# A change to a kernel

A Trainium2 kernel in raw Bass. Each change is traced through the code before it is run; then its result is given, and at the end why.

## The inputs

From the reference program:

~~~python
kernel_name = 'mk_cond_resid_d4_seqx_r2_4bebe5'
~~~

The reference program's inputs, by name, type and shape:

~~~text
x: float32 [32, 128, 2048]
cond_128: float32 [32, 128]
fside_S_0: float32 [128]
L0_cond_W0: float32 [128, 128]
L0_cond_b0: float32 [128]
L0_cond_W1: float32 [128, 128]
L0_cond_b1: float32 [128]
L0_cond_W2: float32 [128, 8]
L0_cond_b2: float32 [8]
L0_cond_weight: float32 [8, 128, 128, 1]
L0_cond_bias_k: float32 [8, 128]
L1_cond_weight: float32 [128, 32, 9]
L1_cond_c_weight: float32 [128, 128]
L2_cond_W0: float32 [128, 128]
L2_cond_b0: float32 [128]
L2_cond_W1: float32 [128, 128]
L2_cond_b1: float32 [128]
L2_cond_W2: float32 [128, 8]
L2_cond_b2: float32 [8]
L2_cond_weight: float32 [8, 128, 128, 1]
L2_cond_bias_k: float32 [8, 128]
L3_cond_W0: float32 [128, 128]
L3_cond_b0: float32 [128]
L3_cond_W1: float32 [128, 128]
L3_cond_b1: float32 [128]
L3_cond_W2: float32 [128, 8]
L3_cond_b2: float32 [8]
L3_cond_weight: float32 [8, 128, 128, 1]
L3_cond_bias_k: float32 [8, 128]
~~~

## The kernel

This version passes the check below. Parts that the changes do not touch are left out, as marked.

~~~python
import itertools
from contextlib import ExitStack
import concourse.bass as bass
from concourse import mybir
F32 = mybir.dt.float32
F32R = mybir.dt.float32r
ALU = mybir.AluOpType
ACT = mybir.ActivationFunctionType
AX_X = mybir.AxisListType.X
P = 128
B = 32
L = 2048
K = 8
PH = 4
G = 4
CG = P // G
T = L // PH
TAPS = 9
SHIFTS = 3
TAPMATS = SHIFTS * PH
NL = 3
OG = 16
NOG = P // OG
HO = OG // 2
HALF_ROWS = P // 2
ROUND = 2
ROUNDS = NOG // ROUND
MIXES = NL * ROUNDS
DMA = 16
PAIR = 2
QUAD = 4
HALVES = 2
PER = PH // HALVES
YBUFS = 4
CONV_A = 18
LAG = 3
LAST_WAIT = 5
# ... lines 38 to 41 left out
N_ONES = N_B2 + K
NB = NL * B
NET_COLS = N_ONES + NB
def half_rows(h):
    return slice(HALF_ROWS * h, HALF_ROWS * (h + 1))
def rows(g):
    return slice(CG * g, CG * (g + 1))
def wait(eng, semaphore, value):
    if value > 0:
        eng.wait_ge(semaphore, value)
def cond_resid_kernel(nc, x, net, consts, mix, bias, conv, c_weight, w3, out):
    with ExitStack() as ctx:
        def sb(name, shape, dt=F32):
            return ctx.enter_context(nc.sbuf_tensor(name, shape, dt))
        def sem(name):
            return ctx.enter_context(nc.semaphore(name))
        def two(name, shape, dt=F32):
            return [sb(f"{name}{j}", shape, dt) for j in range(2)]
        x_sb = two("x_sb", [P, G, T])
        x_hi = two("x_hi", [P, PER, T], F32R)
# ... lines 62 to 71 left out
        a0_rep = sb("a0_rep", [P, 2, G, PAIR, P])
# ... lines 73 to 81 left out
        eye_sb, diagonal_sb = consts_sb[:, 0:P], consts_sb[:, P:P + OG]
        mask_sb = consts_sb[:, P + OG:P + OG + HO]
        fside_sb, eye32_sb = consts_sb[:, P + OG + HO:P + OG + HO + G], consts_sb[:, P + OG + HO + G:]
        a0_dram = nc.dram_tensor("a0_pairs", [B // PAIR, P, PAIR * P], F32).ap()
        m_dram = nc.dram_tensor("m_pairs", [B // PAIR, P, PAIR * P], F32).ap()
        conv_f = sb("conv_f", [P, TAPMATS, P])
        cw_sb = sb("cw_sb", [P, G, P])
        bias_sb = sb("bias_sb", [K, NL, P])
        att3_sb = sb("att3_sb", [P, B])
        hid0 = sb("hid0", [P, NL, B])
        hid1 = sb("hid1", [P, NL, B])
        lmax = sb("lmax", [NB, 1])
        lsub = sb("lsub", [NB, K])
        lexp = sb("lexp", [NB, K])
        lsum = sb("lsum", [NB, 1])
        linv = sb("linv", [NB, 1])
        exps = sb("exps", [NB, 2, K, HO])
        inverses = sb("inverses", [NB, NB])
        att_hi = sb("att_hi", [P, NL, B], F32R)
        att_t = sb("att_t", [K, NL, B])
        c2_att = sb("c2_att", [P, NOG, B])
        def by_og(flat, at):
            return flat[:, at:at + NOG * P].rearrange("p (g m) -> p g m", g=NOG)
        m_flat = m_all[:].rearrange("p n m -> p (n m)")
        mix_f = [by_og(m_flat, NOG * P * n) for n in range(NL)]
        mix_diagonal = [m_flat[:, NOG * P * n:NOG * P * n + NOG * (P + OG)].rearrange(
            "p (g m) -> p g m", g=NOG)[:, :, 0:OG] for n in range(NL)]
        bias2_rows = by_og(a0_rep[:].rearrange("p s g k m -> p (s g k m)"), NOG * P)[0:K]
        rep_flat = m_rep[:].rearrange("p s g k m -> p (s g k m)")
        net_sb = rep_flat[:, 0:NET_COLS]
        w3_sb = by_og(rep_flat, NOG * P)
        x2_flat = [[b[:].rearrange("p g t -> p (g t)") for b in pair] for pair in (x2_hi, x2_lo)]
        mix_parts = [[by_og(x2_flat[half][n // 2], NOG * P * (n % 2)) for half in range(2)] for n in range(NL)]
        def by_batch(flat, at):
            return flat[:, at:at + B * HO].rearrange("p (b o) -> p b o", b=B)
        spread = [[by_batch(b[:].rearrange("p j m -> p (j m)"), 0) for b in (conv_hi, conv_lo)]]
        spread += [[by_batch(x2_flat[half][1], NOG * P + B * HO * n) for half in range(2)] for n in range(NL - 1)]
# ... lines 119 to 125 left out
        def banks(name, n):
            return ctx.enter_context(nc.psum_tensor(name, [P, n, T], F32))
        cv_ps = banks("cv_ps", G)
        aux_ps = banks("aux_ps", G)
        net_loaded = sem("net_loaded")
        net2_loaded = sem("net2_loaded")
        consts_loaded = sem("consts_loaded")
        mix_loaded = [sem(f"mix_loaded{n}") for n in range(NL)]
        bias_loaded = sem("bias_loaded")
        conv_loaded = sem("conv_loaded")
        e_loaded = sem("e_loaded")
        x_loaded = [sem(f"x_loaded{j}") for j in range(2)]
        x_first = [sem(f"x_first{j}") for j in range(2)]
        a0_rep_loaded = [sem(f"a0_rep_loaded{j}") for j in range(2)]
        m_rep_loaded = [sem(f"m_rep_loaded{j}") for j in range(2)]
        stored = [sem(f"stored{j}") for j in range(YBUFS)]
# ... lines 142 to 149 left out
        exp_done = sem("exp_done")
        exps_ready = sem("exps_ready")
        linv_made = sem("linv_made")
        inverses_made = sem("inverses_made")
        att_made = sem("att_made")
        att_split = sem("att_split")
        att3_ready = sem("att3_ready")
        att_t_made = sem("att_t_made")
        att_t_ready = sem("att_t_ready")
        spread_hi = [sem(f"spread_hi{n}") for n in range(NL)]
        spread_lo = [sem(f"spread_lo{n}") for n in range(NL)]
        mix_split = [sem(f"mix_split{n}") for n in range(NL)]
        mix_made = sem("mix_made")
        mix_eyed = [sem(f"mix_eyed{n}") for n in range(NL)]
        mix_out_v = sem("mix_out_v")
        mix_out_a = sem("mix_out_a")
        c_made = sem("c_made")
        bias_out = sem("bias_out")
        c2_att_ready = sem("c2_att_ready")
        e_made = sem("e_made")
# ... lines 170 to 176 left out
        x_hi_done = sem("x_hi_done")
        x_lo_done = sem("x_lo_done")
        l0_done = sem("l0_done")
        x1_hi_done = sem("x1_hi_done")
# ... lines 181 to 188 left out
        RING = len(prep_ps)
        MIX_RING = 3
        def mix_bank(n, half):
            return (*prep_ps, aux_ps[:, 2, :], aux_ps[:, 3, :])[2 * (n % MIX_RING) + half]
        def mix_columns(n, half):
            layer, j = n // ROUNDS, ROUND * OG * (n % ROUNDS)
            to = a0_all if layer == 0 else a23_all[layer - 1]
            return to[:, :, j:j + ROUND * OG].rearrange("p b (g h o) -> p h g b o", g=ROUND, h=2)[:, half]
        h_ps = [[cv_ps[:, h, 0:B]] + [aux_ps[:, 2 * h + n, 0:B] for n in range(NL - 1)] for h in range(2)]
        logits_ps = cv_ps[:, 2, 0:K]
        d_ps = aux_ps[:, 1, 128:128 + G * B].rearrange("p (g n) -> p g n", g=G)
        c2_ps = aux_ps[:, 3, 256:256 + NOG * B].rearrange("p (g n) -> p g n", g=NOG)
        c0_ps = aux_ps[:, 1, 256:256 + B]
        att_ps = aux_ps[:, 0, 0:NB].rearrange("p (n b) -> p n b", b=B)
        att_lo_ps = aux_ps[:, 0, 128:128 + NB].rearrange("p (n b) -> p n b", b=B)
        att_t_ps = aux_ps[0:K, 1, 0:NB].rearrange("k (n b) -> k n b", b=B)
        QUAD_RING = RING - 1
        e_ps = prep_ps[QUAD_RING][:, 0:B]
        block = ctx.enter_context(nc.Block())
        @block.sync
        def _(sp):
            def load_half(n, h):
                sp.dma_start(x_sb[n % 2][:, PER * h:PER * (h + 1)],
                             x[n, :, PER * h:PER * (h + 1), :]).then_inc(x_first[h], DMA)
            def load(n):
                wait(sp, x_lo_done, HALVES * (n - 1))
                sp.dma_start(x_sb[n % 2][:], x[n]).then_inc(x_loaded[n % 2], DMA)
            def save(src, scratch, first, last, saved):
                sp.dma_start(scratch[first:last].rearrange("q p x -> p q x"),
                             src[:, PAIR * first:PAIR * last, :].rearrange("p (q n) m -> p q (n m)",
                                                                           n=PAIR)).then_inc(saved, DMA)
            def replicate(scratch, dst, loaded, pair, phases):
                for p in phases:
                    sp.dma_start(dst[rows(p), pair % 2].rearrange("c g n m -> c g (n m)"),
                                 scratch[pair].rearrange("(g c) x -> c g x", g=G)).then_inc(loaded[pair % 2], DMA)
            def replicate_a0(pair, phases):
                if pair < B // PAIR:
                    sp.wait_ge(a0_saved[min(pair, 1)], DMA)
                    wait(sp, a0_split, 2 * PAIR * (pair - 1))
                    replicate(a0_dram, a0_rep, a0_rep_loaded, pair, phases)
            def replicate_m(pair, phases):
                if pair < B // PAIR:
                    sp.wait_ge(m_saved[min(PAIR * pair // QUAD, 1)], DMA)
                    wait(sp, m_split, 2 * PAIR * (pair - 1))
                    replicate(m_dram, m_rep, m_rep_loaded, pair, phases)
            def store_last(p):
                k = HALVES * (B - 1) + p // PER
                if p % 2 == 0:
                    sp.wait_ge(y_out, PH * (B - 1) + p // 2 + 1)
                else:
                    sp.wait_ge(last_out, p // 2 + 1)
                sp.dma_start(out[B - 1, :, p, :], y_all[:, k % YBUFS, p % PER]).then_inc(stored[k % YBUFS], DMA)
            def store(n, h):
                k = HALVES * n + h
                sp.wait_ge(y_out, PH * n + PER * (h + 1))
                sp.dma_start(out[n, :, PER * h:PER * (h + 1), :], y_all[:, k % YBUFS]).then_inc(stored[k % YBUFS], DMA)
            sp.dma_start(net_sb[:, :N_W1], net[:, :N_W1]).then_inc(net_loaded, DMA)
            sp.dma_start(net_sb[:, N_W1:], net[:, N_W1:]).then_inc(net2_loaded, DMA)
            sp.dma_start(mix_f[0], mix[:, 0]).then_inc(mix_loaded[0], DMA)
            sp.dma_start(consts_sb[:], consts).then_inc(consts_loaded, DMA)
            for n in range(1, NL):
                sp.dma_start(mix_f[n], mix[:, n]).then_inc(mix_loaded[n], DMA)
            sp.dma_start(cw_sb[:], c_weight).then_inc(bias_loaded, DMA)
            sp.dma_start(bias_sb[:], bias[:, :NL * P].rearrange("k (n m) -> k n m", n=NL)).then_inc(bias_loaded, DMA)
            load_half(0, 0)
            load_half(0, 1)
            sp.dma_start(conv_f[:], conv).then_inc(conv_loaded, DMA)
            sp.dma_start(bias2_rows, bias[:, NL * P:].rearrange("k (g m) -> k g m", g=NOG)).then_inc(e_loaded, DMA)
            sp.dma_start(w3_sb, w3).then_inc(e_loaded, DMA)
            load(1)
            sp.wait_ge(mix_out_v, ROUNDS)
            sp.wait_ge(mix_out_a, ROUNDS)
            save(a0_all, a0_dram, 0, 1, a0_saved[0])
            replicate_a0(0, range(PH))
            save(a0_all, a0_dram, 1, B // PAIR, a0_saved[1])
            load(2)
            sp.wait_ge(c_made, 1)
            replicate_a0(1, range(PH))
            sp.wait_ge(m_out, 1)
            save(m_all, m_dram, 0, QUAD // PAIR, m_saved[0])
            sp.wait_ge(e_made, 1)
            sp.wait_ge(bias_out, 2)
            replicate_m(0, range(PH))
            load(3)
            sp.wait_ge(m_out, B // QUAD)
            save(m_all, m_dram, QUAD // PAIR, B // PAIR, m_saved[1])
            for n in range(B):
# ... lines 276 to 289 left out
        def _(pe):
            def hidden(layer, n):
                pe.wait_ge(net2_loaded if layer else net_loaded, DMA)
                if layer:
                    pe.wait_ge(gelus[0], n + 1)
                w, a = (w1_sb[:, n, :], hid0[:, n, :]) if layer else (w0_sb[:, n, :], cond_sb)
                pe.matmul(h_ps[layer][n], w, a, start=True, stop=True).then_inc(h_made[layer], 1)
            def logits():
                pe.matmul(logits_ps[0:NB], ones_sb, b2_sb, start=True, stop=False, skip_group_check=True)
                for n in range(NL):
                    pe.wait_ge(gelus[1], n + 1)
                    mm = pe.matmul(logits_ps[rows(n)], hid1[:, n, :], w2_sb[:, n, :], start=False, stop=True,
                                   skip_group_check=True)
                mm.then_inc(logits_made, 1)
            def attention():
                pe.wait_ge(exps_ready, 1)
                pe.wait_ge(inverses_made, 1)
                pe.matmul(att_ps.rearrange("p n b -> p (n b)"), exps[:].rearrange("q h k o -> q (h k o)"),
                          inverses[:], start=True, stop=True).then_inc(att_made, 1)
                pe.matmul(att_t_ps.rearrange("k n b -> k (n b)"), lexp[:], inverses[:], start=True,
                          stop=True).then_inc(att_t_made, 1)
            def warm(n):
                for _ in range(n):
                    pe.matmul(prep_ps[RING - 1][:, 0:P], w0_sb[:, 0, :], w0_sb[:, 1, :], start=True, stop=True)
            def bias_d():
                pe.wait_ge(bias_loaded, 2 * DMA)
                pe.wait_ge(att_t_ready, 1)
                for g in range(G):
                    pe.matmul(d_ps[:, g, :], cw_sb[:, g, :], cond_sb, start=True, stop=True)
            def mixture(n):
                layer, j = n // ROUNDS, n % ROUNDS
                wait(pe, mix_out_v, n + 1 - MIX_RING)
                wait(pe, mix_out_a, n + 1 - MIX_RING)
                (w_hi, w_lo), (a_hi, a_lo) = mix_parts[layer], spread[layer]
                for k, (w, a) in enumerate(((w_hi, a_hi), (w_lo, a_hi), (w_hi, a_lo))):
                    if j == 0:
                        pe.wait_ge(mix_split[layer], min(k, 1) + 1)
                        pe.wait_ge((spread_hi, spread_lo)[k // 2][layer], 1)
                    for i in range(ROUND):
                        for h in range(2):
                            mm = pe.matmul(mix_bank(n, h)[:, B * HO * i:B * HO * (i + 1)],
                                           w[half_rows(h), ROUND * j + i, :],
                                           a[half_rows(h)].rearrange("p b o -> p (b o)"), start=(k == 0 and i == 0),
                                           stop=(k == 2), skip_group_check=True)
                mm.then_inc(mix_made, 1)
            def quad_product(m):
                if m == 0:
                    pe.wait_ge(mix_out_v, MIXES)
                    pe.wait_ge(mix_out_a, MIXES)
                wait(pe, m_out, m + 1 - QUAD_RING)
                for k in range(QUAD):
                    n = QUAD * m + k
                    mm = pe.matmul(prep_ps[m % QUAD_RING][:, P * k:P * (k + 1)], a23_all[0][:, n, :],
                                   a23_all[1][:, n, :], start=True, stop=True)
                mm.then_inc(m_made, 1)
            def bias_0():
                pe.matmul(c0_ps, bias_sb[:, 0, :], att_t[:, 0, :], start=True, stop=True)
            def bias_2(groups):
                pe.wait_ge(e_loaded, 2 * DMA)
                for g in groups:
                    mm = pe.matmul(c2_ps[:, g, :], bias2_rows[:, g, :], att_t[:, 1, :], start=True, stop=True)
                return mm
            def bias_e(groups):
                if 0 in groups:
                    pe.wait_ge(c2_att_ready, 1)
                    for n in range(1, NL):
                        pe.matmul(e_ps, bias_sb[:, n, :], att_t[:, n, :], start=(n == 1), stop=False)
                for g in groups:
                    mm = pe.matmul(e_ps, w3_sb[:, g, :], c2_att[:, g, :], start=False, stop=(g == NOG - 1))
                return mm
            def layer0_steps(n, p):
                if n == 0 and p == 0:
                    pe.wait_ge(spread_lo[NL - 1], 1)
                    pe.wait_ge(att_t_ready, 1)
                    pe.wait_ge(c2_att_ready, 1)
                    pe.wait_ge(bias_out, 2)
                pe.wait_ge(a0_split, 2 * (n + 1))
                wait(pe, y_out, PH * (n - 3) + p + 1)
                i, steps = 0, 3 * G
                for g in range(G):
                    h = g // PER
                    if g % PER == 0:
                        pe.wait_ge(x_lo_done, HALVES * n + h + 1)
                    for w, a in ((a0_hi, x_hi), (a0_lo, x_hi), (a0_hi, x_lo)):
                        mm = pe.matmul(aux_ps[:, p, :], w[n % 2][rows(p), g, :], a[h][rows(p), g % PER, :],
                                       start=(i == 0), stop=(i == steps - 1))
                        i += 1
                        if i == steps:
                            mm.then_inc(l0_done, 1)
                        yield
# ... lines 380 to 397 left out
            def out_bank(n, p):
                return (cv_ps if n == B - 1 else aux_ps)[:, p, :]
# ... lines 400 to 415 left out
            def lane(g):
                for _ in range(LAG * g):
                    yield
                for n in range(B - 1):
                    yield from layer0_steps(n + 1, g)
                    conv = conv_steps(n, g)
                    if 0 < n < B - 2:
                        yield from itertools.islice(conv, CONV_A)
                        yield from out_steps(n - 1, g)
                    yield from conv
                yield from out_steps(B - 3, g)
                yield from conv_steps(B - 1, g)
                yield from out_steps(B - 2, g)
                for _ in range(LAST_WAIT - LAG * g):
                    yield
                yield from out_steps(B - 1, g)
            def in_turn(quads):
                while sum([next(q, True) is None for q in quads]):
                    pass
            for n in range(NL):
                hidden(0, n)
            for n in range(NL):
                hidden(1, n)
            logits()
            warm(4)
            attention()
            for n in range(MIXES):
                mixture(n)
            bias_d()
            bias_0()
            quad_product(0)
            bias_2(range(0, 4))
            quad_product(1)
            bias_2(range(4, NOG)).then_inc(c_made, 1)
            quad_product(2)
            quad_product(3)
            in_turn([layer0_steps(0, p) for p in range(PH)])
            quad_product(4)
            bias_e(range(0, 4))
            quad_product(5)
            bias_e(range(4, NOG)).then_inc(e_made, 1)
            quad_product(6)
            quad_product(7)
            in_turn([lane(g) for g in range(G)])
        @block.scalar
        def _(act):
            def gelu(layer, n):
                bias, to = ((b0_sb, hid0), (b1_sb, hid1))[layer]
                act.wait_ge(h_made[layer], n + 1)
                nc.scalar.activation(to[:, n, :], h_ps[layer][n], ACT.Gelu, bias=bias[:, n:n + 1]).then_inc(gelus[layer], 1)
            def mix_evacuate(n):
                act.wait_ge(mix_made, n + 1)
                nc.scalar.activation(mix_columns(n, 1),
                                     mix_bank(n, 1).rearrange("p (g b o) -> p g b o", g=ROUND, b=B),
                                     ACT.Identity).then_inc(mix_out_a, 1)
            for layer in range(2):
                for n in range(NL):
                    gelu(layer, n)
            act.wait_ge(logits_less_max, 1)
            nc.scalar.activation(lexp[:], lsub[:], ACT.Exp).then_inc(exp_done, 1)
            act.wait_ge(exp_done, 1)
            nc.scalar.activation(exps[:], lexp[:].unsqueeze(1).unsqueeze(3).to_broadcast([NB, 2, K, HO]),
                                 ACT.Identity).then_inc(exps_ready, 1)
            act.wait_ge(consts_loaded, DMA)
            act.wait_ge(linv_made, 1)
            nc.scalar.activation(inverses[:], eye_sb[0:NB, 0:NB], ACT.Identity,
                                 scale=linv[:]).then_inc(inverses_made, 1)
            def split_x_hi(h):
                act.wait_ge(x_first[h], DMA)
                nc.scalar.activation(x_hi[h][:], x_sb[0][:, PER * h:PER * (h + 1)], ACT.Identity).then_inc(x_hi_done, 1)
            def split_mix_hi(n):
                act.wait_ge(mix_eyed[n], 1)
                nc.scalar.activation(mix_parts[n][0], mix_f[n], ACT.Identity).then_inc(mix_split[n], 1)
            def x1_out(n):
                for p in range(PH):
                    act.wait_ge(l0_done, PH * n + p + 1)
                    nc.scalar.activation(x1_hi[n % 2][:, p, 1:T + 1], aux_ps[:, p, :], ACT.Identity,
                                         bias=c0_all[:, n:n + 1]).then_inc(x1_hi_done, 1)
            def x2_out(n):
                for g in range(G):
                    act.wait_ge(conv_done, PH * n + g + 1)
                    nc.scalar.activation(x2_hi[n % 2][:, g, :], cv_ps[:, g, :], ACT.Identity,
                                         bias=d_all[:, n, g:g + 1]).then_inc(x2_hi_done, 1)
            def evacuate_y(n, phases=range(PH)):
                for p in phases:
                    k = HALVES * n + p // PER
                    if p % PER == 0:
                        wait(act, stored[k % YBUFS], DMA * (k // YBUFS))
                    act.wait_ge(y_done, PH * n + p + 1)
                    bank = cv_ps if n == B - 1 else aux_ps
                    nc.scalar.activation(y_all[:, k % YBUFS, p % PER, :], bank[:, p, :], ACT.Identity,
                                         bias=e_all[:, n:n + 1]).then_inc(y_out, 1)
            def m_evacuate(m):
                act.wait_ge(m_made, m + 1)
                nc.scalar.activation(m_all[:, QUAD * m:QUAD * (m + 1), :].rearrange("p n m -> p (n m)"),
                                     prep_ps[m % QUAD_RING], ACT.Identity).then_inc(m_out, 1)
            split_mix_hi(1)
            split_mix_hi(2)
            for n in range(MIXES):
                mix_evacuate(n)
            split_x_hi(0)
            split_x_hi(1)
            for m in range(4):
                m_evacuate(m)
            act.wait_ge(bias_out, 2)
            x1_out(0)
            for m in range(4, B // QUAD):
                m_evacuate(m)
            for n in range(B):
                if 0 < n:
                    x2_out(n - 1)
                if n + 1 < B:
                    x1_out(n + 1)
                if n == 1:
                    act.wait_ge(e_out, 1)
                if 0 < n < B - 2:
                    evacuate_y(n - 1)
            evacuate_y(B - 3)
            x2_out(B - 1)
            evacuate_y(B - 2)
            evacuate_y(B - 1, range(0, PH, 2))
        @block.gpsimd
        def _(pool):
            for j in range(2):
                for buf in (x1_hi[j], x1_lo[j]):
                    nc.gpsimd.memset(buf[:, :, 0:T + 2:T + 1].bitcast(F32), 0.0).then_inc(zero_cols, 1)
            def add_identity(n):
                pool.wait_ge(mix_loaded[n], DMA)
                nc.gpsimd.tensor_tensor(mix_diagonal[n], mix_diagonal[n],
                                        diagonal_sb.unsqueeze(1).to_broadcast([P, NOG, OG]),
                                        ALU.add).then_inc(mix_eyed[n], 1)
            def split_mix_lo(n):
                pool.wait_ge(mix_eyed[n], 1)
                pool.wait_ge(mix_split[n], 1)
                nc.gpsimd.tensor_tensor(mix_parts[n][1], mix_f[n], mix_parts[n][0].bitcast(F32),
                                        ALU.subtract).then_inc(mix_split[n], 1)
            def split_a0(n):
                pair = n // PAIR
                src = a0_rep[:, pair % 2, :, n % PAIR, :]
                pool.wait_ge(a0_rep_loaded[pair % 2], DMA * PH * (pair // 2 + 1))
                wait(pool, l0_done, PH * (n - 1))
                nc.gpsimd.tensor_copy(a0_hi[n % 2][:], src).then_inc(a0_split, 1)
                pool.wait_ge(a0_split, 2 * n + 1)
                nc.gpsimd.tensor_tensor(a0_lo[n % 2][:], src, a0_hi[n % 2][:].bitcast(F32),
                                        ALU.subtract).then_inc(a0_split, 1)
            def split_m(n):
                pair = n // PAIR
                src = m_rep[:, pair % 2, :, n % PAIR, :]
                pool.wait_ge(m_rep_loaded[pair % 2], DMA * PH * (pair // 2 + 1))
                wait(pool, y_done, PH * (n - 1))
                nc.gpsimd.tensor_copy(m_hi[n % 2][:], src).then_inc(m_split, 1)
                pool.wait_ge(m_split, 2 * n + 1)
                nc.gpsimd.tensor_tensor(m_lo[n % 2][:], src, m_hi[n % 2][:].bitcast(F32),
                                        ALU.subtract).then_inc(m_split, 1)
            pool.wait_ge(consts_loaded, DMA)
            add_identity(0)
            add_identity(1)
            split_mix_lo(0)
            add_identity(2)
            split_mix_lo(1)
            split_mix_lo(2)
            pool.wait_ge(conv_loaded, DMA)
            for q in range(PH):
                centre = conv_f[:, PH + q, rows(q)]
                nc.gpsimd.tensor_tensor(centre, centre, eye32_sb, ALU.add).then_inc(pool_chain, 1)
            pool.wait_ge(pool_chain, PH)
            pool.wait_ge(mix_made, ROUNDS)
            nc.gpsimd.tensor_copy(conv_hi[:], conv_f[:]).then_inc(conv_split, 1)
            pool.wait_ge(conv_split, 1)
            nc.gpsimd.tensor_tensor(conv_lo[:], conv_f[:], conv_hi[:].bitcast(F32), ALU.subtract).then_inc(conv_split, 1)
            split_a0(0)
            split_a0(1)
            for n in range(B):
                if n + 2 < B:
                    split_a0(n + 2)
                split_m(n)
        @block.vector
        def _(dve):
            steps = [0]
            def after(ins):
                steps[0] += 1
                ins.then_inc(chain, 1)
                dve.wait_ge(chain, steps[0])
            def mix_evacuate(n):
                dve.wait_ge(mix_made, n + 1)
                nc.vector.tensor_copy(mix_columns(n, 0),
                                      mix_bank(n, 0).rearrange("p (g b o) -> p g b o", g=ROUND,
                                                               b=B)).then_inc(mix_out_v, 1)
            def split_x_lo(n, h):
                dve.wait_ge(x_hi_done, HALVES * n + h + 1)
                nc.vector.tensor_tensor(x_lo[h][:], x_sb[n % 2][:, PER * h:PER * (h + 1)], x_hi[h][:].bitcast(F32),
                                        ALU.subtract).then_inc(x_lo_done, 1)
            def split_x(n, h):
                dve.wait_ge(x_loaded[n % 2], DMA * ((n + 1) // 2 if n % 2 else n // 2))
                wait(dve, l0_done, PH * n)
                nc.vector.tensor_copy(x_hi[h][:], x_sb[n % 2][:, PER * h:PER * (h + 1)]).then_inc(x_hi_done, 1)
                split_x_lo(n, h)
            def x1_out(n):
                for p in range(PH):
                    dve.wait_ge(x1_hi_done, PH * n + p + 1)
                    nc.vector.scalar_tensor_tensor(x1_lo[n % 2][:, p, 1:T + 1], aux_ps[:, p, :], c0_all[:, n:n + 1],
                                                   x1_hi[n % 2][:, p, 1:T + 1].bitcast(F32), ALU.add,
                                                   ALU.subtract).then_inc(x1_lo_done, 1)
            def x2_out(n):
                for g in range(G):
                    dve.wait_ge(x2_hi_done, PH * n + g + 1)
                    nc.vector.scalar_tensor_tensor(x2_lo[n % 2][:, g, :], cv_ps[:, g, :], d_all[:, n, g:g + 1],
                                                   x2_hi[n % 2][:, g, :].bitcast(F32), ALU.add,
                                                   ALU.subtract).then_inc(x2_lo_done, 1)
            def spread_part(layer, half):
                src = (att_ps, att_lo_ps)[half][:, layer, :]
                nc.vector.tensor_tensor(spread[layer][half], src.unsqueeze(2).to_broadcast([P, B, HO]),
                                        mask_sb.unsqueeze(1).to_broadcast([P, B, HO]),
                                        ALU.mult).then_inc((spread_hi, spread_lo)[half][layer], 1)
            dve.wait_ge(mix_eyed[0], 1)
            nc.vector.tensor_copy(mix_parts[0][0], mix_f[0]).then_inc(mix_split[0], 1)
            dve.wait_ge(logits_made, 1)
            after(nc.vector.tensor_reduce(lmax[:], logits_ps[0:NB], AX_X, ALU.max))
            nc.vector.tensor_tensor(lsub[:], logits_ps[0:NB], lmax[:].to_broadcast([NB, K]),
                                    ALU.subtract).then_inc(logits_less_max, 1)
            dve.wait_ge(exp_done, 1)
            after(nc.vector.tensor_reduce(lsum[:], lexp[:], AX_X, ALU.add))
            nc.vector.reciprocal(linv[:], lsum[:]).then_inc(linv_made, 1)
            dve.wait_ge(consts_loaded, DMA)
            dve.wait_ge(att_made, 1)
            spread_part(0, 0)
            nc.vector.tensor_copy(att_hi[:], att_ps).then_inc(att_split, 1)
            dve.wait_ge(att_split, 1)
            nc.vector.tensor_tensor(att_lo_ps, att_ps, att_hi[:].bitcast(F32), ALU.subtract).then_inc(att_split, 1)
            dve.wait_ge(att_split, 2)
            spread_part(0, 1)
            spread_part(1, 0)
            spread_part(1, 1)
            nc.vector.tensor_copy(att3_sb[:], att_ps[:, 2, :]).then_inc(att3_ready, 1)
            dve.wait_ge(att_t_made, 1)
            nc.vector.tensor_copy(att_t[:], att_t_ps).then_inc(att_t_ready, 1)
            mix_evacuate(0)
            spread_part(2, 0)
            mix_evacuate(1)
            spread_part(2, 1)
            for n in range(2, MIXES):
                mix_evacuate(n)
            split_x_lo(0, 0)
            split_x_lo(0, 1)
            dve.wait_ge(c_made, 1)
            nc.vector.tensor_copy(c0_all[:], c0_ps).then_inc(bias_out, 1)
            nc.vector.tensor_tensor(d_all[:].rearrange("p n g -> p g n"), d_ps,
                                    fside_sb.unsqueeze(2).to_broadcast([P, G, B]), ALU.add).then_inc(bias_out, 1)
            dve.wait_ge(att3_ready, 1)
            nc.vector.tensor_tensor(c2_att[:], c2_ps, att3_sb[:].unsqueeze(1).to_broadcast([P, NOG, B]),
                                    ALU.mult).then_inc(c2_att_ready, 1)
            dve.wait_ge(bias_out, 2)
            x1_out(0)
            split_x(1, 0)
            split_x(1, 1)
            dve.wait_ge(e_made, 1)
            nc.vector.tensor_copy(e_all[:], e_ps).then_inc(e_out, 1)
            for n in range(B + 1):
                if 0 < n:
                    x2_out(n - 1)
                if n + 1 < B:
# ... lines 677 to 680 left out
            for p in range(1, PH, 2):
                k = HALVES * (B - 1) + p // PER
                dve.wait_ge(stored[k % YBUFS], DMA * (k // YBUFS))
                dve.wait_ge(y_done, PH * (B - 1) + p + 1)
                nc.vector.tensor_scalar(y_all[:, k % YBUFS, p % PER, :], cv_ps[:, p, :], e_all[:, B - 1:B], None,
                                        ALU.add).then_inc(last_out, 1)
_INS = ["x", "net", "consts", "mix", "bias", "conv", "c_weight", "w3"]
def kernel(**inputs):
# ... lines 689 to 693 left out
    def stack(name, axis):
        return np.stack([a[f"{n}_cond_{name}"] for n in layers], axis=axis)
# ... lines 696 to 703 left out
    def by_phase(m):
        m = m.reshape(m.shape[0], G, 1, CG)
        return np.broadcast_to(m, (m.shape[0], G, PH, CG)).reshape(m.shape[0], G, P)
    def by_columns(m):
        return m.reshape(K, NOG, 2, HO, P).transpose(2, 0, 3, 1, 4).reshape(P, NOG, P)
    w = [a[f"{n}_cond_weight"][..., 0] for n in layers]
    laid = {
# ... lines 711 to 715 left out
                                               np.zeros((P - NL, K + NB), np.float32)])], axis=1),
        "consts": np.concatenate([np.eye(P, dtype=np.float32), np.eye(OG, dtype=np.float32).reshape(2, 1, HO, OG).repeat(K, 1).reshape(P, OG),
                                  np.tile(np.eye(HO, dtype=np.float32), (2 * K, 1)),
                                  by_phase(a["fside_S_0"].reshape(1, P))[0].T,
                                  np.tile(np.eye(CG, dtype=np.float32), (G, 1))], axis=1),
        "mix": np.stack([by_columns(w[0]), by_columns(w[1].transpose(0, 2, 1)), by_columns(w[2])], axis=1),
        "bias": np.concatenate([stack("bias_k", 1).reshape(K, NL * P), np.broadcast_to(
            a["L2_cond_bias_k"].reshape(K, NOG, 2, 1, HO), (K, NOG, 2, K, HO)).reshape(K, NOG * P)], axis=1),
        "w3": by_columns(w[2].transpose(0, 2, 1)),
        "conv": conv.reshape(P, TAPMATS, P),
        "c_weight": by_phase(a["L1_cond_c_weight"].T),
    }
    nc = bacc.Bacc("TRN2", target_bir_lowering=False, num_devices=1)
    arrays, args = {}, []
    for name in _INS:
        v = np.ascontiguousarray(laid[name])
        arrays[f"in_{name}_dram"] = v
        args.append(nc.dram_tensor(f"in_{name}_dram", v.shape, mybir.dt.from_np(v.dtype), kind="ExternalInput").ap())
    args.append(nc.dram_tensor("out_dram", (B, P, PH, T), F32, kind="ExternalOutput").ap())
# ... lines 735 to 738 left out
~~~

## The check

Each version is built for the chip and then run in the instruction-level simulator with its race detector on. The run must end, and the outputs must be finite and agree with the reference within bounds. A version can fail by a data race, a semaphore race, a deadlock, NaN or inf, wrong values, a read of memory that it has not written, or a refusal by the build. The simulator fills memory that was never written with NaN and refuses most reads of bytes that still belong to an earlier tile.

## Change 1, to the kernel above

~~~diff
--- before.py
+++ after.py
@@ -87,7 +87,8 @@
         conv_f = sb("conv_f", [P, TAPMATS, P])
         cw_sb = sb("cw_sb", [P, G, P])
         bias_sb = sb("bias_sb", [K, NL, P])
-        att3_sb = sb("att3_sb", [P, B])
+        att3_diag = sb("att3_diag", [K, K, B])
+        ones_k = sb("ones_k", [K, P])
         hid0 = sb("hid0", [P, NL, B])
         hid1 = sb("hid1", [P, NL, B])
         lmax = sb("lmax", [NB, 1])
@@ -99,17 +100,17 @@
         inverses = sb("inverses", [NB, NB])
         att_hi = sb("att_hi", [P, NL, B], F32R)
         att_t = sb("att_t", [K, NL, B])
-        c2_att = sb("c2_att", [P, NOG, B])
+        c2_sb = sb("c2_sb", [P, B])
+        c2_att = sb("c2_att", [P, K, B])
         def by_og(flat, at):
             return flat[:, at:at + NOG * P].rearrange("p (g m) -> p g m", g=NOG)
         m_flat = m_all[:].rearrange("p n m -> p (n m)")
         mix_f = [by_og(m_flat, NOG * P * n) for n in range(NL)]
         mix_diagonal = [m_flat[:, NOG * P * n:NOG * P * n + NOG * (P + OG)].rearrange(
             "p (g m) -> p g m", g=NOG)[:, :, 0:OG] for n in range(NL)]
-        bias2_rows = by_og(a0_rep[:].rearrange("p s g k m -> p (s g k m)"), NOG * P)[0:K]
         rep_flat = m_rep[:].rearrange("p s g k m -> p (s g k m)")
         net_sb = rep_flat[:, 0:NET_COLS]
-        w3_sb = by_og(rep_flat, NOG * P)
+        w3_sb = rep_flat[:, K * P:2 * K * P].rearrange("p (k m) -> p k m", k=K)
         x2_flat = [[b[:].rearrange("p g t -> p (g t)") for b in pair] for pair in (x2_hi, x2_lo)]
         mix_parts = [[by_og(x2_flat[half][n // 2], NOG * P * (n % 2)) for half in range(2)] for n in range(NL)]
         def by_batch(flat, at):
@@ -132,6 +133,7 @@
         consts_loaded = sem("consts_loaded")
         mix_loaded = [sem(f"mix_loaded{n}") for n in range(NL)]
         bias_loaded = sem("bias_loaded")
+        c_weight_loaded = sem("c_weight_loaded")
         conv_loaded = sem("conv_loaded")
         e_loaded = sem("e_loaded")
         x_loaded = [sem(f"x_loaded{j}") for j in range(2)]
@@ -153,7 +155,8 @@
         inverses_made = sem("inverses_made")
         att_made = sem("att_made")
         att_split = sem("att_split")
-        att3_ready = sem("att3_ready")
+        ones_set = sem("ones_set")
+        att3_diag_ready = sem("att3_diag_ready")
         att_t_made = sem("att_t_made")
         att_t_ready = sem("att_t_ready")
         spread_hi = [sem(f"spread_hi{n}") for n in range(NL)]
@@ -197,7 +200,8 @@
         h_ps = [[cv_ps[:, h, 0:B]] + [aux_ps[:, 2 * h + n, 0:B] for n in range(NL - 1)] for h in range(2)]
         logits_ps = cv_ps[:, 2, 0:K]
         d_ps = aux_ps[:, 1, 128:128 + G * B].rearrange("p (g n) -> p g n", g=G)
-        c2_ps = aux_ps[:, 3, 256:256 + NOG * B].rearrange("p (g n) -> p g n", g=NOG)
+        c2_ps = aux_ps[:, 1, 256 + B:256 + 2 * B]
+        att3_ps = aux_ps[:, 0, 256:256 + K * B].rearrange("p (k n) -> p k n", k=K)
         c0_ps = aux_ps[:, 1, 256:256 + B]
         att_ps = aux_ps[:, 0, 0:NB].rearrange("p (n b) -> p n b", b=B)
         att_lo_ps = aux_ps[:, 0, 128:128 + NB].rearrange("p (n b) -> p n b", b=B)
@@ -246,15 +250,14 @@
             sp.dma_start(net_sb[:, N_W1:], net[:, N_W1:]).then_inc(net2_loaded, DMA)
             sp.dma_start(mix_f[0], mix[:, 0]).then_inc(mix_loaded[0], DMA)
             sp.dma_start(consts_sb[:], consts).then_inc(consts_loaded, DMA)
+            sp.dma_start(cw_sb[:], c_weight).then_inc(c_weight_loaded, DMA)
             for n in range(1, NL):
                 sp.dma_start(mix_f[n], mix[:, n]).then_inc(mix_loaded[n], DMA)
-            sp.dma_start(cw_sb[:], c_weight).then_inc(bias_loaded, DMA)
-            sp.dma_start(bias_sb[:], bias[:, :NL * P].rearrange("k (n m) -> k n m", n=NL)).then_inc(bias_loaded, DMA)
+            sp.dma_start(bias_sb[:], bias.rearrange("k (n m) -> k n m", n=NL)).then_inc(bias_loaded, DMA)
             load_half(0, 0)
             load_half(0, 1)
             sp.dma_start(conv_f[:], conv).then_inc(conv_loaded, DMA)
-            sp.dma_start(bias2_rows, bias[:, NL * P:].rearrange("k (g m) -> k g m", g=NOG)).then_inc(e_loaded, DMA)
-            sp.dma_start(w3_sb, w3).then_inc(e_loaded, DMA)
+            sp.dma_start(w3_sb, w3.rearrange("p (k m) -> p k m", k=K)).then_inc(e_loaded, DMA)
             load(1)
             sp.wait_ge(mix_out_v, ROUNDS)
             sp.wait_ge(mix_out_a, ROUNDS)
@@ -262,7 +265,6 @@
             replicate_a0(0, range(PH))
             save(a0_all, a0_dram, 1, B // PAIR, a0_saved[1])
             load(2)
-            sp.wait_ge(c_made, 1)
             replicate_a0(1, range(PH))
             sp.wait_ge(m_out, 1)
             save(m_all, m_dram, 0, QUAD // PAIR, m_saved[0])
@@ -312,8 +314,7 @@
                 for _ in range(n):
                     pe.matmul(prep_ps[RING - 1][:, 0:P], w0_sb[:, 0, :], w0_sb[:, 1, :], start=True, stop=True)
             def bias_d():
-                pe.wait_ge(bias_loaded, 2 * DMA)
-                pe.wait_ge(att_t_ready, 1)
+                pe.wait_ge(c_weight_loaded, DMA)
                 for g in range(G):
                     pe.matmul(d_ps[:, g, :], cw_sb[:, g, :], cond_sb, start=True, stop=True)
             def mixture(n):
@@ -342,20 +343,22 @@
                     mm = pe.matmul(prep_ps[m % QUAD_RING][:, P * k:P * (k + 1)], a23_all[0][:, n, :],
                                    a23_all[1][:, n, :], start=True, stop=True)
                 mm.then_inc(m_made, 1)
-            def bias_0():
+            def biases():
+                pe.wait_ge(bias_loaded, DMA)
+                pe.wait_ge(ones_set, 1)
+                pe.wait_ge(att3_diag_ready, 1)
                 pe.matmul(c0_ps, bias_sb[:, 0, :], att_t[:, 0, :], start=True, stop=True)
-            def bias_2(groups):
-                pe.wait_ge(e_loaded, 2 * DMA)
-                for g in groups:
-                    mm = pe.matmul(c2_ps[:, g, :], bias2_rows[:, g, :], att_t[:, 1, :], start=True, stop=True)
-                return mm
-            def bias_e(groups):
-                if 0 in groups:
+                pe.matmul(att3_ps.rearrange("p k n -> p (k n)"), ones_k[:], att3_diag[:].rearrange("j k n -> j (k n)"),
+                          start=True, stop=True)
+                pe.matmul(c2_ps, bias_sb[:, 1, :], att_t[:, 1, :], start=True, stop=True).then_inc(c_made, 1)
+            def bias_e(options):
+                if 0 in options:
+                    pe.wait_ge(e_loaded, DMA)
                     pe.wait_ge(c2_att_ready, 1)
                     for n in range(1, NL):
                         pe.matmul(e_ps, bias_sb[:, n, :], att_t[:, n, :], start=(n == 1), stop=False)
-                for g in groups:
-                    mm = pe.matmul(e_ps, w3_sb[:, g, :], c2_att[:, g, :], start=False, stop=(g == NOG - 1))
+                for k in options:
+                    mm = pe.matmul(e_ps, w3_sb[:, k, :], c2_att[:, k, :], start=False, stop=(k == K - 1))
                 return mm
             def layer0_steps(n, p):
                 if n == 0 and p == 0:
@@ -437,23 +440,19 @@
             for n in range(NL):
                 hidden(1, n)
             logits()
-            warm(4)
+            warm(2)
+            bias_d()
+            warm(1)
             attention()
             for n in range(MIXES):
                 mixture(n)
-            bias_d()
-            bias_0()
-            quad_product(0)
-            bias_2(range(0, 4))
-            quad_product(1)
-            bias_2(range(4, NOG)).then_inc(c_made, 1)
-            quad_product(2)
-            quad_product(3)
+            biases()
+            for m in range(5):
+                quad_product(m)
+            bias_e(range(0, 4))
             in_turn([layer0_steps(0, p) for p in range(PH)])
-            quad_product(4)
-            bias_e(range(0, 4))
             quad_product(5)
-            bias_e(range(4, NOG)).then_inc(e_made, 1)
+            bias_e(range(4, K)).then_inc(e_made, 1)
             quad_product(6)
             quad_product(7)
             in_turn([lane(g) for g in range(G)])
@@ -480,9 +479,11 @@
             act.wait_ge(linv_made, 1)
             nc.scalar.activation(inverses[:], eye_sb[0:NB, 0:NB], ACT.Identity,
                                  scale=linv[:]).then_inc(inverses_made, 1)
-            def split_x_hi(h):
-                act.wait_ge(x_first[h], DMA)
-                nc.scalar.activation(x_hi[h][:], x_sb[0][:, PER * h:PER * (h + 1)], ACT.Identity).then_inc(x_hi_done, 1)
+            def split_x_hi(n, h):
+                act.wait_ge((x_loaded[1] if n else x_first[h]), DMA)
+                wait(act, l0_done, PH * n)
+                wait(act, x_hi_done, (HALVES * n + h) * n)
+                nc.scalar.activation(x_hi[h][:], x_sb[n][:, PER * h:PER * (h + 1)], ACT.Identity).then_inc(x_hi_done, 1)
             def split_mix_hi(n):
                 act.wait_ge(mix_eyed[n], 1)
                 nc.scalar.activation(mix_parts[n][0], mix_f[n], ACT.Identity).then_inc(mix_split[n], 1)
@@ -513,13 +514,14 @@
             split_mix_hi(2)
             for n in range(MIXES):
                 mix_evacuate(n)
-            split_x_hi(0)
-            split_x_hi(1)
-            for m in range(4):
+            split_x_hi(0, 0)
+            split_x_hi(0, 1)
+            for m in range(5):
                 m_evacuate(m)
             act.wait_ge(bias_out, 2)
             x1_out(0)
-            for m in range(4, B // QUAD):
+            split_x_hi(1, 1)
+            for m in range(5, B // QUAD):
                 m_evacuate(m)
             for n in range(B):
                 if 0 < n:
@@ -536,6 +538,7 @@
             evacuate_y(B - 1, range(0, PH, 2))
         @block.gpsimd
         def _(pool):
+            nc.gpsimd.memset(ones_k[:], 1.0).then_inc(ones_set, 1)
             for j in range(2):
                 for buf in (x1_hi[j], x1_lo[j]):
                     nc.gpsimd.memset(buf[:, :, 0:T + 2:T + 1].bitcast(F32), 0.0).then_inc(zero_cols, 1)
@@ -569,8 +572,8 @@
                                         ALU.subtract).then_inc(m_split, 1)
             pool.wait_ge(consts_loaded, DMA)
             add_identity(0)
+            split_mix_lo(0)
             add_identity(1)
-            split_mix_lo(0)
             add_identity(2)
             split_mix_lo(1)
             split_mix_lo(2)
@@ -610,8 +613,8 @@
                 wait(dve, l0_done, PH * n)
                 nc.vector.tensor_copy(x_hi[h][:], x_sb[n % 2][:, PER * h:PER * (h + 1)]).then_inc(x_hi_done, 1)
                 split_x_lo(n, h)
-            def x1_out(n):
-                for p in range(PH):
+            def x1_out(n, phases=range(PH)):
+                for p in phases:
                     dve.wait_ge(x1_hi_done, PH * n + p + 1)
                     nc.vector.scalar_tensor_tensor(x1_lo[n % 2][:, p, 1:T + 1], aux_ps[:, p, :], c0_all[:, n:n + 1],
                                                    x1_hi[n % 2][:, p, 1:T + 1].bitcast(F32), ALU.add,
@@ -627,12 +630,12 @@
                 nc.vector.tensor_tensor(spread[layer][half], src.unsqueeze(2).to_broadcast([P, B, HO]),
                                         mask_sb.unsqueeze(1).to_broadcast([P, B, HO]),
                                         ALU.mult).then_inc((spread_hi, spread_lo)[half][layer], 1)
-            dve.wait_ge(mix_eyed[0], 1)
-            nc.vector.tensor_copy(mix_parts[0][0], mix_f[0]).then_inc(mix_split[0], 1)
             dve.wait_ge(logits_made, 1)
             after(nc.vector.tensor_reduce(lmax[:], logits_ps[0:NB], AX_X, ALU.max))
             nc.vector.tensor_tensor(lsub[:], logits_ps[0:NB], lmax[:].to_broadcast([NB, K]),
                                     ALU.subtract).then_inc(logits_less_max, 1)
+            dve.wait_ge(mix_eyed[0], 1)
+            nc.vector.tensor_copy(mix_parts[0][0], mix_f[0]).then_inc(mix_split[0], 1)
             dve.wait_ge(exp_done, 1)
             after(nc.vector.tensor_reduce(lsum[:], lexp[:], AX_X, ALU.add))
             nc.vector.reciprocal(linv[:], lsum[:]).then_inc(linv_made, 1)
@@ -646,9 +649,11 @@
             spread_part(0, 1)
             spread_part(1, 0)
             spread_part(1, 1)
-            nc.vector.tensor_copy(att3_sb[:], att_ps[:, 2, :]).then_inc(att3_ready, 1)
             dve.wait_ge(att_t_made, 1)
             nc.vector.tensor_copy(att_t[:], att_t_ps).then_inc(att_t_ready, 1)
+            nc.vector.tensor_tensor(att3_diag[:], att_t_ps[:, 2, :].unsqueeze(1).to_broadcast([K, K, B]),
+                                    eye_sb[0:K, 0:K].unsqueeze(2).to_broadcast([K, K, B]),
+                                    ALU.mult).then_inc(att3_diag_ready, 1)
             mix_evacuate(0)
             spread_part(2, 0)
             mix_evacuate(1)
@@ -661,13 +666,14 @@
             nc.vector.tensor_copy(c0_all[:], c0_ps).then_inc(bias_out, 1)
             nc.vector.tensor_tensor(d_all[:].rearrange("p n g -> p g n"), d_ps,
                                     fside_sb.unsqueeze(2).to_broadcast([P, G, B]), ALU.add).then_inc(bias_out, 1)
-            dve.wait_ge(att3_ready, 1)
-            nc.vector.tensor_tensor(c2_att[:], c2_ps, att3_sb[:].unsqueeze(1).to_broadcast([P, NOG, B]),
+            after(nc.vector.tensor_copy(c2_sb[:], c2_ps))
+            nc.vector.tensor_tensor(c2_att[:], att3_ps, c2_sb[:].unsqueeze(1).to_broadcast([P, K, B]),
                                     ALU.mult).then_inc(c2_att_ready, 1)
+            split_x(1, 0)
             dve.wait_ge(bias_out, 2)
-            x1_out(0)
-            split_x(1, 0)
-            split_x(1, 1)
+            x1_out(0, range(0, PER))
+            split_x_lo(1, 1)
+            x1_out(0, range(PER, PH))
             dve.wait_ge(e_made, 1)
             nc.vector.tensor_copy(e_all[:], e_ps).then_inc(e_out, 1)
             for n in range(B + 1):
@@ -719,9 +725,8 @@
                                   by_phase(a["fside_S_0"].reshape(1, P))[0].T,
                                   np.tile(np.eye(CG, dtype=np.float32), (G, 1))], axis=1),
         "mix": np.stack([by_columns(w[0]), by_columns(w[1].transpose(0, 2, 1)), by_columns(w[2])], axis=1),
-        "bias": np.concatenate([stack("bias_k", 1).reshape(K, NL * P), np.broadcast_to(
-            a["L2_cond_bias_k"].reshape(K, NOG, 2, 1, HO), (K, NOG, 2, K, HO)).reshape(K, NOG * P)], axis=1),
-        "w3": by_columns(w[2].transpose(0, 2, 1)),
+        "bias": stack("bias_k", 1).reshape(K, NL * P),
+        "w3": w[2].transpose(2, 0, 1).reshape(P, K * P),
         "conv": conv.reshape(P, TAPMATS, P),
         "c_weight": by_phase(a["L1_cond_c_weight"].T),
     }
~~~

### Trace

**Step 1. The hunks in order.**
- Buffers: `att3_sb` goes. `att3_diag` [8,8,32], `ones_k` [8,128] and `c2_sb` [128,32] arrive. `c2_att` stays 256 columns. `bias2_rows` leaves `a0_rep`. `w3_sb` stays columns 1024 to 2047 of `rep_flat`.
- Semaphores: `c_weight_loaded`, `ones_set` and `att3_diag_ready` are new, and `att3_ready` goes.
- PSUM: `c2_ps` moves to aux bank 1, columns 288 to 319. `att3_ps` takes aux bank 0, columns 256 to 511.
- SP: `cw_sb` loads earlier, `bias_loaded` and `e_loaded` each have one DMA, and the `c_made` wait is dropped.
- PE: `bias_d` moves before `attention`, `biases` is new, five quads precede layer 0, and `bias_e` runs over K options.
- ACT: `split_x_hi(1, 1)` is added, and five `m_evacuate` calls precede `x1_out(0)`.
- Pool: a memset is added and `split_mix_lo(0)` runs earlier.
- DVE: the layer-0 mix copy comes later, `att3_diag` is built, `split_x(1, 0)` moves before `x1_out(0)`, and `x1_out(0)` is cut in two.
- Host: new layouts for `bias` and `w3`.

**Step 2. Space.** Growth is 1024 + 512 + 128 - 128 = 1536 bytes per partition. The tensor list is partly left out, so no total can be formed.

**Step 3. Does the new bias arithmetic match?** `att3_diag[j,k,n]` is `att_t_ps[j,2,n]` times the identity. The ones matmul sums over j and gives att[k,n] on all 128 partitions. `c2_ps` is `bias_sb[:,1,:]` against `att_t[:,1,:]`, the pair that `bias_e` already uses for n = 1. `w[2].transpose(2,0,1)` gives [in, k, out], so `w3_sb[:, k, :]` contracts over `in` with `c2_att[in,k,b]`. That is the same sum as before. Each multiply has one PSUM input, and the matmul output is 256 fp32 columns. Values and operands hold.

**Step 4. Who writes the new names before they are read?** `ones_k` comes from Pool under `ones_set`. `att3_diag` comes from DVE under `att3_diag_ready`, and its reads of `eye_sb` follow DVE's `consts_loaded` wait. `c2_sb` is wrapped in `after`. `bias_sb` is covered by `bias_loaded` at 16, `cw_sb` by `c_weight_loaded`, and `w3_sb` by `e_loaded` at 16. `cond_sb` was already waited for in `hidden(0, n)`. All are covered.

**Step 5. Can `bias_d` collide in aux bank 1?** The earlier reader is ACT's gelu(0,2), and `hidden(1, 2)` waited `gelus[0]` at 3. Attention writes columns 0 to 95 of that bank, and `d_ps` is 128 to 255 and already complete, so cleared bits do not matter. DVE reads `att_t_ps` twice, and PE next writes that bank in `biases`, after `pe.wait_ge(att3_diag_ready, 1)`. That closes it.

**Step 6. Can `att3_ps` collide in aux bank 0?** The last DVE read of the bank is `spread_part(2, 1)`. `mixture(8)` waits `spread_lo[2]`, and `biases` follows `mixture(11)`. DVE reads c0, d, c2 and att3 after `c_made`, which sits on the last matmul. The first layer-0 steps wait `c2_att_ready` and `bias_out`. Ordered.

**Step 7. Removed SP wait.** It guarded `bias2_rows` in slot 1 of `a0_rep`. No visible reader of those bytes remains, and `replicate_a0(1)` still waits `a0_saved[1]`.

**Step 8. Is there a cycle at the start?** DVE does `lsub`, then waits `mix_eyed[0]`, which Pool gives from `mix_loaded[0]` and the constants. Pool's `split_mix_lo(0)` waits for DVE's copy, which needs logits from PE and ACT's gelus. Neither needs a later Pool instruction. ACT's `split_mix_hi(1)` waits `mix_eyed[1]`, which comes next on Pool. No cycle.

**Step 9. Are the `x_hi_done` increments ordered?** ACT gives 1 and 2. DVE's `split_x(1, 0)` gives 3, after `split_x_lo(0, 1)` waited 2. ACT's `split_x_hi(1, 1)` waits (2+1)*1 = 3 and gives 4. DVE's `split_x_lo(1, 1)` waits 4 before it can make 5. `load(3)` waits `x_lo_done` at 4, so both reads of `x_sb[1]` come first. The semaphore is sound.

**Step 10. Quads and progress.** ACT evacuates quads 0 to 4 first, and PE issues those five before layer 0. Quad 5 waits `m_out` at 3, quad 6 at 4, quad 7 at 5. All those values come from evacuations before ACT's `x1_out(0)`. DVE's `split_x(1, 0)` waits `l0_done` at 4, which PE reaches after `c2_att_ready`, already given. No deadlock is found.

**Step 11. What did `split_x(1, 0)` order by standing after `x1_out(0)`?** Layer 0 of batch 1 writes `aux_ps[:, p, :]` with `start=(i == 0)`. The readers of batch 0 in that bank are ACT's `x1_out(0)`, `nc.scalar.activation(x1_hi[...], aux_ps[:, p, :], ...)`, and DVE's `scalar_tensor_tensor(x1_lo[...], aux_ps[:, p, :], ...)`. So batch 1's first matmul must come after both.

The waits in `layer0_steps(1, p)` up to its first matmul are these:
- The `n == 0 and p == 0` block is skipped.
- `a0_split` at 4: Pool's `split_a0(1)` waits `a0_rep_loaded[0]` and `l0_done` at 4*(1-1) = 0, so no reader is implied.
- `y_out` at 4*(1-3)+p+1, which is -7 for p = 0 and -4 for p = 3. `wait` issues nothing.
- At g = 0, `x_lo_done` at 2*1+0+1 = 3.

In the earlier kernel `x_lo_done` reached 3 only after DVE's four `x1_out(0)` instructions, each behind `x1_hi_done`, so it covered DVE and ACT. Now `split_x(1, 0)` gives 3 before `x1_out(0, range(0, PER))`. Its own waits are `x_loaded[1]`, `l0_done` at 4 and `x_hi_done` at 3, none of which says a reader has finished.

**Step 12. Does an earlier PE wait cover it?** Between `layer0_steps(0, p)` and the lanes stand quad 5, `bias_e(range(4, K))`, quad 6 and quad 7. Their strongest wait is `m_out` at 5, from `m_evacuate(4)`. That used to stand after ACT's `x1_out(0)` and now stands before it. `lane(0)` begins directly with `layer0_steps(1, 0)`, because LAG*0 is no delay. The `x_lo_done` at 4 wait, reached at g = 2, comes after the first write, and DVE still has phases 2 and 3 to read. So batch 1's matmul into aux bank 0 is unordered with both readers. Banks 1 to 3 are exposed too, since a lag in steps is only PE issue order. The PSUM page of the Trainium skill says that a TensorE write and another engine's access to one bank and quadrant need a semaphore, and that the hardware does not arbitrate.

**Step 13. Left-out lines.** `conv_steps` and its waits are partly left out. They come after the first `layer0_steps(1, 0)` matmul in lane 0 and cannot order it. The handover of `e_ps` to the convolution banks cannot be judged from the printed lines.

**Step 14. Weighing.** Arithmetic, loads, semaphores and progress hold. The missing order between `aux_ps` readers of batch 0 and the layer-0 matmuls of batch 1 is structural. Both former covers, `x_lo_done` 3 and `m_out` 5, moved ahead of `x1_out(0)`. If a schedule overlaps them, values could also be lost, but the race would be met first. The forecast is a data race on PSUM.

Verdict before the run: it fails with a data race (chance of passing: 5 in 100).

### Result

The version failed with a data race.

~~~text
PsumBankConflict: PSUM bank conflict (core 0): PE WRITE(aux_ps) and the earlier Activation READ(aux_ps) both use PSUM bank 4, partitions 0-31, and nothing orders them: the earlier instruction is Activation instruction #31 and engine PE is only synchronized with Activation instructions through #30.
Prior Instruction I-9674 : ACT Activation wait:S[l0_done]>=1 out=[dt.float32r@x1_hi0_set+1:[[2056, 128], [1, 512]]] in=[dt.float32@aux_ps_set:[[2048, 128], [1, 512]], dt.float32@c0_all_set:[[32, 128], [1, 1]], 1, 0] func=ActivationFunctionType.Identity  update:S[x1_hi_done]++1
Current Instruction I-855 :  PE Matmult wait:S[x_lo_done]>=3 out=[dt.float32@aux_ps_set:[[2048, 128], [1, 512]]] in=[dt.float32r@x_hi0_set:[[1024, 32], [1, 512]], dt.float32r@a0_hi1_set:[[512, 32], [1, 128]]] start_tensor_calc=True stop_tensor_calc=False tile_size=(32, 128) tile_position=(0, 0) 
~~~

## Trying a fix

Steps 11 and 12 found this fault. Bank 4 is `aux_ps[:, 0, :]`; I-9674 is ACT's `x1_out(0)` read after `l0_done` 1, and I-855 is batch 1's first matmul, held only by `x_lo_done` 3. A repair must order each phase behind both batch-0 readers.

~~~diff
--- before.py
+++ after.py
@@ -369,4 +369,6 @@
                 pe.wait_ge(a0_split, 2 * (n + 1))
                 wait(pe, y_out, PH * (n - 3) + p + 1)
+                if n == 1:
+                    pe.wait_ge(x1_lo_done, p + 1)
                 i, steps = 0, 3 * G
                 for g in range(G):
~~~

`x1_lo_done` at p + 1 comes from DVE's read of phase p, which itself waited for ACT's `x1_hi_done` at p + 1, so all four banks are ordered behind both readers. Neither reader needs a lane: `split_x_hi(1, 1)` and `split_x_lo(1, 1)` need only `l0_done` 4, so no cycle arises. Memory is unchanged. The remaining risk is the handover of quad and `e_ps` banks in the left-out convolution waits. Chance of passing: 85 in 100.

The patched version passed the check.

The run confirms that the added wait orders batch 1's layer-0 writes behind both readers; it tests no bank alone, and the patched version was not run on a chip. This cures the fault and keeps every line of the change. By the code, moving DVE's `x1_out(0)` back before `split_x(1, 0)` would also order them; that was not run.

"held only by `x_lo_done` 3": `a0_split` at 4 also holds that matmul, but implies no reader. "need only `l0_done` 4": `split_x_hi(1, 1)` also needs `x_loaded[1]` and `x_hi_done` 3, and `split_x_lo(1, 1)` needs `x_hi_done` 4. The cycle is still absent. The forecast's risk in the `e_ps` handover rested on left-out lines.

## Why change 1 failed

The deciding rule comes from the message and from the PSUM page of the Trainium skill: two engines on one bank and quadrant need a semaphore between them. Before the change, the place of DVE's `x1_out(0)` ahead of the third `x_lo_done` protected these lines, and ACT's `x1_out(0)` stood ahead of the fifth `m_out`. The page says that the chip does not arbitrate, so a chip would be exposed to collision errors and wrong reads. Not run on a chip.

The trace in hindsight. The forecast of a data race was right, by the right cause. Steps 11 and 12 decided it and hold. The failing run reported only ACT's read of phase 0; it did not test the DVE reader or banks 1 to 3, and the patched version orders all of them. It keeps the new bias arithmetic, the loads, the early `bias_d` and the five early quads, so its pass supports steps 3 to 10 in the simulator. Step 10's `m_out` values need `QUAD_RING` = 3. The line that defines `prep_ps` is left out, but `mix_bank` indexes six banks, the last two of them in `aux_ps`, which points to four in `prep_ps`. Step 13 left the `e_ps` handover open because of left-out lines; the check found no fault there.

To carry over. When a producer step is hoisted above reads of a PSUM bank, list every wait that its semaphore satisfied on the bank's next writer, and check that some remaining wait still implies those reads. Do the same for evacuations moved across the reads on the other engine.
